# Re-timed side work in the two FFN phases: earlier norms for block 1, gate stages spread over the Vector engine's steps, and the output copy split from its transposes

A Trainium2 kernel in raw Bass, reviewed for correctness before it was run.

## The reference

~~~python
import numpy as np
import jax
import jax.numpy as jnp
def _softmax(x, axis=-1):
    return jax.nn.softmax(x, axis=axis)
def _gelu(x):
    return jax.nn.gelu(x, approximate=True)
def _silu(x):
    return jax.nn.silu(x)
def _sigmoid(x):
    return jax.nn.sigmoid(x)
def _layernorm(x, axis=-1, eps=1e-05):
    m = jnp.mean(x, axis=axis, keepdims=True)
    v = jnp.var(x, axis=axis, keepdims=True)
    return (x - m) / jnp.sqrt(v + eps)
def _scatter_add(tgt, idx, src, axis=0):
    return tgt.at[idx].add(src)
def _segment_sum(src, seg, n):
    return jax.ops.segment_sum(src, seg, n)
kernel_name = 'mk_macaron_d1_jaxref_r8_69a994'
def setup_inputs(seed: int=0):
    np.random.seed(seed)
    _w = jnp.asarray
    def _L0_attn_setup():
        import jax, jax.numpy as jnp
        import numpy as np
        EMBED_DIM = 128
        LAMBDA_INIT = 0.8
        EPS = 1e-05
        key = jax.random.key(seed)
        ks = jax.random.split(key, 8)
        D = EMBED_DIM
        x = jax.random.normal(ks[0], (4, 256, D), dtype=jnp.float32)
        s = 1.0 / np.sqrt(D)
        w_q12 = jax.random.uniform(ks[1], (D, 2 * D), jnp.float32, -s, s)
        w_k12 = jax.random.uniform(ks[2], (D, 2 * D), jnp.float32, -s, s)
        w_v = jax.random.uniform(ks[3], (D, D), jnp.float32, -s, s)
        lambda_q1 = 0.1 * jax.random.normal(ks[4], (D,), jnp.float32)
        lambda_k1 = 0.1 * jax.random.normal(ks[5], (D,), jnp.float32)
        lambda_q2 = 0.1 * jax.random.normal(ks[6], (D,), jnp.float32)
        lambda_k2 = 0.1 * jax.random.normal(ks[7], (D,), jnp.float32)
        return {'x': x, 'w_q12': w_q12, 'w_k12': w_k12, 'w_v': w_v, 'lambda_q1': lambda_q1, 'lambda_k1': lambda_k1, 'lambda_q2': lambda_q2, 'lambda_k2': lambda_k2}
    _L0_attn_in = _L0_attn_setup()
    def _L0_ffn_setup():
        import jax, jax.numpy as jnp
        import numpy as np
        DIM = 128
        INTER = 128
        E = 8
        TOPK = 2
        ROUTE_SCALE = 1.0
        SHARED_INTER = 256
        B, S = (4, 256)
        def _moe_forward(x, gate_w, gate_b, w1, b1, w3, b3, w2, b2, ws1, bs1, ws3, bs3, ws2, bs2):
            Bq, Sq, D = x.shape
            xt = x.reshape(-1, D)
            logits = (xt @ gate_w.T + gate_b).astype(jnp.float32)
            scores = jax.nn.softmax(logits, axis=-1)
            top_w, top_i = jax.lax.top_k(scores, TOPK)
            weights = (top_w * ROUTE_SCALE).astype(x.dtype)
            gate_dense = jnp.sum(jax.nn.one_hot(top_i, E, dtype=x.dtype) * weights[..., None], axis=1)
            def expert(w1e, b1e, w3e, b3e, w2e, b2e):
                h = jax.nn.silu(xt @ w1e.T + b1e) * (xt @ w3e.T + b3e)
                return h @ w2e.T + b2e
            outs = jax.vmap(expert)(w1, b1, w3, b3, w2, b2)
            y = jnp.einsum('etd,te->td', outs, gate_dense)
            z = jax.nn.silu(xt @ ws1.T + bs1) * (xt @ ws3.T + bs3) @ ws2.T + bs2
            return (y + z).reshape(Bq, Sq, D)
        key = jax.random.key(seed)
        ks = jax.random.split(key, 10)
        def w(k, shape, scale=0.02):
            return jax.random.normal(k, shape, jnp.float32) * scale
        return {'x': jax.random.normal(ks[0], (B, S, DIM), jnp.float32), 'gate_w': w(ks[1], (E, DIM)), 'gate_b': jnp.zeros((E,), jnp.float32), 'w1': w(ks[2], (E, INTER, DIM)), 'b1': jnp.zeros((E, INTER), jnp.float32), 'w3': w(ks[3], (E, INTER, DIM)), 'b3': jnp.zeros((E, INTER), jnp.float32), 'w2': w(ks[4], (E, DIM, INTER)), 'b2': jnp.zeros((E, DIM), jnp.float32), 'ws1': w(ks[5], (SHARED_INTER, DIM)), 'bs1': jnp.zeros((SHARED_INTER,), jnp.float32), 'ws3': w(ks[6], (SHARED_INTER, DIM)), 'bs3': jnp.zeros((SHARED_INTER,), jnp.float32), 'ws2': w(ks[7], (DIM, SHARED_INTER)), 'bs2': jnp.zeros((DIM,), jnp.float32)}
    _L0_ffn_in = _L0_ffn_setup()
    _d = {'L0_attn_x': _L0_attn_in['x'], 'L0_attn_w_q12': _L0_attn_in['w_q12'], 'L0_attn_w_k12': _L0_attn_in['w_k12'], 'L0_attn_w_v': _L0_attn_in['w_v'], 'L0_attn_lambda_q1': _L0_attn_in['lambda_q1'], 'L0_attn_lambda_k1': _L0_attn_in['lambda_k1'], 'L0_attn_lambda_q2': _L0_attn_in['lambda_q2'], 'L0_attn_lambda_k2': _L0_attn_in['lambda_k2'], 'L0_ffn_gate_w': _L0_ffn_in['gate_w'], 'L0_ffn_gate_b': _L0_ffn_in['gate_b'], 'L0_ffn_w1': _L0_ffn_in['w1'], 'L0_ffn_b1': _L0_ffn_in['b1'], 'L0_ffn_w3': _L0_ffn_in['w3'], 'L0_ffn_b3': _L0_ffn_in['b3'], 'L0_ffn_w2': _L0_ffn_in['w2'], 'L0_ffn_b2': _L0_ffn_in['b2'], 'L0_ffn_ws1': _L0_ffn_in['ws1'], 'L0_ffn_bs1': _L0_ffn_in['bs1'], 'L0_ffn_ws3': _L0_ffn_in['ws3'], 'L0_ffn_bs3': _L0_ffn_in['bs3'], 'L0_ffn_ws2': _L0_ffn_in['ws2'], 'L0_ffn_bs2': _L0_ffn_in['bs2']}
    _x0 = _d['L0_attn_x']
    _d['L0_attn_x'] = jax.random.normal(jax.random.fold_in(jax.random.key(seed), 1), (1, 2048, 128), dtype=_x0.dtype)
    del _x0
    return _d
def reference(L0_attn_x, L0_attn_w_q12, L0_attn_w_k12, L0_attn_w_v, L0_attn_lambda_q1, L0_attn_lambda_k1, L0_attn_lambda_q2, L0_attn_lambda_k2, L0_ffn_gate_w, L0_ffn_gate_b, L0_ffn_w1, L0_ffn_b1, L0_ffn_w3, L0_ffn_b3, L0_ffn_w2, L0_ffn_b2, L0_ffn_ws1, L0_ffn_bs1, L0_ffn_ws3, L0_ffn_bs3, L0_ffn_ws2, L0_ffn_bs2):
    def _L0_attn_ref(x, w_q12, w_k12, w_v, lambda_q1, lambda_k1, lambda_q2, lambda_k2):
        import jax, jax.numpy as jnp
        import numpy as np
        EMBED_DIM = 128
        LAMBDA_INIT = 0.8
        EPS = 1e-05
        D = x.shape[-1]
        scale = D ** (-0.25)
        q12 = jnp.einsum('bsd,de->bse', x, w_q12)
        k12 = jnp.einsum('bsd,de->bse', x, w_k12)
        q1, q2 = jnp.split(q12, 2, axis=-1)
        k1, k2 = jnp.split(k12, 2, axis=-1)
        v = jnp.einsum('bsd,de->bse', x, w_v)
        attn1 = jnp.einsum('bqd,bkd->bqk', q1, k1) * scale
        attn2 = jnp.einsum('bqd,bkd->bqk', q2, k2) * scale
        lam1 = jnp.exp(jnp.sum(lambda_q1 * lambda_k1))
        lam2 = jnp.exp(jnp.sum(lambda_q2 * lambda_k2))
        lam_full = lam1 - lam2 + LAMBDA_INIT
        diff = jax.nn.softmax(attn1, axis=-1) - lam_full * jax.nn.softmax(attn2, axis=-1)
        out = jnp.einsum('bqk,bkd->bqd', diff, v)
        rms = jnp.sqrt(jnp.mean(out * out, axis=-1, keepdims=True) + EPS)
        return out / rms * (1.0 - LAMBDA_INIT)
    def _L0_ffn_ref(x, gate_w, gate_b, w1, b1, w3, b3, w2, b2, ws1, bs1, ws3, bs3, ws2, bs2):
        import jax, jax.numpy as jnp
        import numpy as np
        DIM = 128
        INTER = 128
        E = 8
        TOPK = 2
        ROUTE_SCALE = 1.0
        SHARED_INTER = 256
        B, S = (4, 256)
        def _moe_forward(x, gate_w, gate_b, w1, b1, w3, b3, w2, b2, ws1, bs1, ws3, bs3, ws2, bs2):
            Bq, Sq, D = x.shape
            xt = x.reshape(-1, D)
            logits = (xt @ gate_w.T + gate_b).astype(jnp.float32)
            scores = jax.nn.softmax(logits, axis=-1)
            top_w, top_i = jax.lax.top_k(scores, TOPK)
            weights = (top_w * ROUTE_SCALE).astype(x.dtype)
            gate_dense = jnp.sum(jax.nn.one_hot(top_i, E, dtype=x.dtype) * weights[..., None], axis=1)
            def expert(w1e, b1e, w3e, b3e, w2e, b2e):
                h = jax.nn.silu(xt @ w1e.T + b1e) * (xt @ w3e.T + b3e)
                return h @ w2e.T + b2e
            outs = jax.vmap(expert)(w1, b1, w3, b3, w2, b2)
            y = jnp.einsum('etd,te->td', outs, gate_dense)
            z = jax.nn.silu(xt @ ws1.T + bs1) * (xt @ ws3.T + bs3) @ ws2.T + bs2
            return (y + z).reshape(Bq, Sq, D)
        return _moe_forward(x, gate_w, gate_b, w1, b1, w3, b3, w2, b2, ws1, bs1, ws3, bs3, ws2, bs2)
    x = L0_attn_x
    x = x + 0.5 * _L0_ffn_ref(_layernorm(x, axis=-1), L0_ffn_gate_w, L0_ffn_gate_b, L0_ffn_w1, L0_ffn_b1, L0_ffn_w3, L0_ffn_b3, L0_ffn_w2, L0_ffn_b2, L0_ffn_ws1, L0_ffn_bs1, L0_ffn_ws3, L0_ffn_bs3, L0_ffn_ws2, L0_ffn_bs2)
    x = x + _L0_attn_ref(_layernorm(x, axis=-1), L0_attn_w_q12, L0_attn_w_k12, L0_attn_w_v, L0_attn_lambda_q1, L0_attn_lambda_k1, L0_attn_lambda_q2, L0_attn_lambda_k2)
    x = x + 0.5 * _L0_ffn_ref(_layernorm(x, axis=-1), L0_ffn_gate_w, L0_ffn_gate_b, L0_ffn_w1, L0_ffn_b1, L0_ffn_w3, L0_ffn_b3, L0_ffn_w2, L0_ffn_b2, L0_ffn_ws1, L0_ffn_bs1, L0_ffn_ws3, L0_ffn_bs3, L0_ffn_ws2, L0_ffn_bs2)
    return x
_drawn_inputs = setup_inputs
def setup_inputs(seed=0):
    import zlib
    import numpy as np
    out = dict(_drawn_inputs(seed))
    spreads = {'L0_ffn_gate_b': (0.0, 0.577),
     'L0_ffn_b1': (0.0, 0.8),
     'L0_ffn_b3': (0.0, 0.8),
     'L0_ffn_b2': (0.0, 0.363),
     'L0_ffn_bs1': (0.0, 0.8),
     'L0_ffn_bs3': (0.0, 0.8),
     'L0_ffn_bs2': (0.0, 0.1)}
    factors = {'L0_attn_lambda_q1': 8.0,
     'L0_attn_lambda_q2': 6.757,
     'L0_attn_lambda_k2': 3.026,
     'L0_ffn_gate_w': 3.004,
     'L0_ffn_w1': 8.0,
     'L0_ffn_w3': 8.0,
     'L0_ffn_w2': 8.0,
     'L0_ffn_ws1': 6.398,
     'L0_ffn_ws3': 6.324,
     'L0_ffn_ws2': 5.778}
    for name, (base, spread) in spreads.items():
        noise = np.random.default_rng([zlib.crc32(name.encode()), seed]).standard_normal(out[name].shape)
        drawn = base * np.exp(spread * noise) if base else spread * noise
        out[name] = jnp.asarray(drawn.astype(out[name].dtype))
    for name, factor in factors.items():
        out[name] = (out[name] * factor).astype(out[name].dtype)
    return out
~~~

## The kernel before

This version passed the check below.

Parts that the change does not touch are left out, as marked.

~~~python
from contextlib import ExitStack
import concourse.bass as bass
from concourse import mybir
from concourse.alu_op_type import AluOpType as ALU
F32 = mybir.dt.float32
F32R = mybir.dt.float32r
ACT = mybir.ActivationFunctionType
AX_X = mybir.AxisListType.X
P = 128
TOP = 2
def macaron(nc, x_in, w_units, cols_in, gate_b, b2_rows, attn_w, lambdas, out):
    T, D = x_in.shape
    E = gate_b.shape[1]
    NT = T // P
    BT = 4
    BLK = BT * P
    NB = NT // BT
    NU = w_units.shape[1] // (3 * P)
    NSH = NU - E
    GT_ = 2
    GRP = GT_ * P
    NG = NT // GT_
    CH = BLK
    NCH = T // CH
    HALF = T // 2
    assert D == P and T == NB * BLK and NCH == 4 and NB * 2 == NG
    SCALE = float(D) ** -0.25
    EPS = 1e-5
    LAMBDA_INIT = 0.8
    LAG = 3
    HR = 4
    WR = 3
    WCH = 2
    NWC = NU // WCH
    ONE, LOW = 2 * E, 32
    GR = LOW + E + 1
    BHI, BLO = 2 * E + 1, E + 1
    with ExitStack() as ctx:
        def sb(name, shape, dt=F32):
            return ctx.enter_context(nc.sbuf_tensor(name, shape, dt))
        def sem(name):
            return ctx.enter_context(nc.semaphore(name))
        WORD = 4
        ARENA = (5 * 2 * BT * GRP + (2 * HR + WR + 1) * BLK + 3 * T) * WORD
# ... lines 45 to 69 left out
        CONSTS = {"exponent": -0.5, "1/D": 1.0 / D, "EPS": EPS}
# ... lines 71 to 100 left out
        CHUNK = 2 * BT * GRP
# ... lines 102 to 123 left out
        slots = [ctx.enter_context(nc.psum_tensor(f"slot{i}", [P, 2 * BLK], F32)) for i in range(2)]
        bank = {i: ctx.enter_context(nc.psum_tensor(f"bank{i}", [P, BLK], F32)) for i in range(4, 8)}
# ... lines 126 to 130 left out
        FFN_TURN, SIDE_TURN = 6, 5
        dt_bank = lambda c: 4 + 2 * (c % 2)
        score_chunk = lambda c: slots[c // 2][:, (c % 2) * CH:(c % 2 + 1) * CH]
        OWN = 1
        SC = 2
        ORDER = 'ABs0123'
        DORDER = '0r1l23mcABe'
        LATE = ("q", "xt", "logits", "o", "gates")
        def diff_done(t, c):
# ... lines 140 to 142 left out
            return diff1_ready, t * each + min(c, SC) - OWN + 1
        dt_chunk = lambda g, c: (0, 5, 6, 4)[c] if g % 2 == 0 else c
        x_in_s = [sem(f"x_in{b}") for b in range(NB)]
        w_in_s = [sem(f"w_in{c}") for c in range(NWC)]
# ... lines 147 to 175 left out
        XT = (0, 1, 0)
        norm_no = lambda ph, b: ph * NB + b
        unit_no = lambda ph, u: (ph // 2) * NB * NU + u
        gated_no = lambda ph, u: (ph // 2) * NB * E + (u // NU) * E + max(u % NU - NSH, 0)
        BATCHES = [(0, 0, BT), (0, BT, BT), (0, 2 * BT, 2 * BT), (2, 0, 2 * BT), (2, 2 * BT, 2 * BT)]
        STAGES = 20
        logits_no = lambda ph, b: (ph // 2) * NB + b
        def released(kind, *at):
            if kind == "xt":
                return xt_low_done, norm_no(*at) + 1
            if kind == "logits":
                return logits_read, logits_no(*at) + 1
            if kind == "gates":
                return gates_t_done, (at[0] // 2) * NB + at[1] + 1
            if kind == "out":
# ... lines 191 to 193 left out
            done = {"a": a_low_done, "v": v_low_done, "q": q_low_done, "o": o_tok_done}[kind]
            return done, (at[0] if at else 0) + 1
        def turned_behind(t, f):
            d = t - 2 + f
            return d, ((2 * (1 - f), 2 * (1 - f) + 1) if 0 <= d < NT else ())
        def attention_side(t, f):
            if (t, f) == (0, 0):
                yield "v", NB - 1
            n = 2 * t + f
            if n % 4 == 0 and n // 4 + 1 < NG:
                yield "q", n // 4 + 1
            g, r = divmod(n - 10, 4)
            for kind, at in (("o", 0), ("add_a", 1), ("add_b", 2)):
                gg = g if r == at else -1
                if 0 <= gg < NG:
                    yield kind, gg
            b, r = divmod(n - 16, 8)
            for kind, at in (("norm_a", 0), ("norm_b", 1), ("xt", 3), ("logits", 5)):
                if r == at and 0 <= b < NB:
                    yield kind, 2, b
            first = n - 30
            if first == 0:
                yield "stages", 3, 0, 2
                yield "exp", 3
            if 1 <= first <= 2:
                yield "stages", 3, 9 * first - 7, 9 * first + 2
            if first == 3:
                yield "gates", 2, 0
                yield "gates", 2, 1
        def side(ph, s):
            if ph == 0:
                for k, lo, hi, at in ((0, 2, 10, 0), (0, 10, STAGES, 1), (1, 2, 7, 6), (1, 7, 12, 7),
                                      (1, 12, 17, 8), (1, 17, STAGES, 9), (2, 2, 5, 11), (2, 5, 8, 12),
                                      (2, 8, 11, 13), (2, 11, 14, 14), (2, 14, 17, 15), (2, 17, STAGES, 16)):
                    if s == at:
                        yield "stages", k, lo, hi
                if s in (1, 3, 5):
                    yield "weights", (s + 3) // 2
                if s == 4:
                    yield "lambda_sums",
                if s == 12:
                    yield "attention_weights",
                if s == 20:
                    yield "a",
                for kind, at in (("norm_a", 0), ("norm_b", 1), ("xt", 2), ("logits", 3)):
                    bb, rr = divmod(s - at, 2)
                    if rr == 0 and 1 <= bb < NB:
                        yield kind, 0, bb
                for k, at in ((1, 5), (2, 10)):
                    if s == at:
                        yield "stages", k, 0, 2
                        yield "exp", k
                for b, at in enumerate((1, 9, 17, 18)):
                    if s == at:
                        yield "gates", 0, b
            if ph == 2:
                if s <= 13:
                    t, f = divmod(2 * NT + s, 2)
                    yield "attention", t, f
                if s == 13:
                    yield "stages", 4, 0, 2
                    yield "exp", 4
                if 14 <= s <= 19:
                    yield "stages", 4, 3 * (s - 14) + 2, 3 * (s - 14) + 5
                if s in (20, 21):
                    yield "gates", 2, s - 18
            for kind, at in (("out", 0), ("norm_a", 1), ("norm_b", 2), ("xt", 3)):
                b, r = divmod(s - NU - LAG - at, NU)
                if r == 0 and 0 <= b < NB and (at == 0 or ph == 0):
                    yield (kind, ph, b) if at == 0 else (kind, 1, b)
            if ph == 0:
                if s in (40, 41, 44):
                    yield "v", (40, 41, 44).index(s)
                if s == 42:
                    yield "q", 0
        FFN_STEPS = {0: NB * NU + LAG + 3, 2: NB * NU + LAG + 1}
        block = ctx.enter_context(nc.Block())
        @block.tensor
        def _(pe):
            last_use = {}
            def bank_free(i):
                if i in last_use:
                    pe.wait_ge(*released(*last_use[i]))
            def use(i, *name):
                bank_free(i)
                use_at[name] = len(use_at), i
                last_use[i] = name
                return bank[i]
            def three(o_ap, stationary, moving, start=True, stop=True):
                (sh, sl), (mh, ml) = stationary, moving
                nc.tensor.matmul(o_ap, sh, mh, start=start, stop=False)
                nc.tensor.matmul(o_ap, sl, mh, start=False, stop=False)
                return nc.tensor.matmul(o_ap, sh, ml, start=False, stop=stop)
            def turn(ps, src, n):
                for j in range(n):
                    last = nc.tensor.transpose(ps[:, j * P:(j + 1) * P], src(j), ident[:])
                last.then_inc(turn_full, 1)
# ... lines 291 to 293 left out
            def xt_parts(ph, a, n):
                return xt_high[XT[ph]][:, a:a + n], xt_low[XT[ph]][:, a:a + n]
            def side_work(i, kind, *at):
                if kind == "xt":
                    ps = use(i, "xt", *at)
                    pe.wait_ge(xn_ready, norm_no(*at) + 1)
                    turn(ps, lambda j: xn[:, j, :], BT)
                if kind == "logits":
                    ph, b = at
                    ps = use(i, "logits", *at)
                    wait_xt(ph, b)
                    for j in range(BT):
                        last = three(ps[:, j * E:(j + 1) * E], xt_parts(ph, (b * BT + j) * P, P), (gw_high[:], gw_low[:]))
                    last.then_inc(turn_full, 1)
                if kind == "gates":
                    ph, b = at
                    ps = use(i, "gates", *at)
                    k = [k for k, (p, t0, n) in enumerate(BATCHES) if p == ph and t0 <= b * BT < t0 + n][0]
                    pe.wait_ge(gate_rows_ready, k + 1)
                    turn(ps, lambda j: gate_rows[:, (b * BT + j) * GR:(b * BT + j) * GR + P], BT)
                if kind == "out":
                    ps = use(i, "out", *at)
                    pe.wait_ge(out_s_done, (at[0] // 2) * NB + at[1] + 1)
                    turn(ps, lambda j: out_s[:, j * P:(j + 1) * P], BT)
                if kind == "a":
                    ps = use(i, "a")
# ... lines 320 to 347 left out
            def ffn(ph):
                for s in range(FFN_STEPS[ph]):
                    b, e = divmod(s, NU)
                    n = unit_no(ph, s)
                    if s < NB * NU:
                        xt_block = xt_parts(ph, b * BLK, BLK)
                        if ph == 0 and b == 0 and e % WCH == 0:
                            pe.wait_ge(w_low_done, e // WCH + 1)
                        if e == 0:
                            wait_xt(ph, b)
                        if ph == 2 and s < 2:
                            pe.wait_ge(exp_done, NCH * (2 * NT - 1) + s + 1)
                        elif n >= 2:
# ... lines 361 to 382 left out
                    if 0 <= r < NB * NU:
# ... lines 384 to 386 left out
                        if re == 0:
# ... lines 388 to 390 left out
                            elif (ph, rb) == (2, 1):
                                pe.wait_ge(gated_done, gated_no(2, NU))
                            elif ob >= 2:
                                pe.wait_ge(out_s_done, ob - 1)
# ... lines 395 to 405 left out
            def scores(t, h):
                g = (t // GT_) % 2
                a = h * GRP + (t % GT_) * P
                if h == 0 and t % GT_ == 0:
                    pe.wait_ge(q_high_done, t // GT_ + 1)
                    pe.wait_ge(q_low_done, t // GT_ + 1)
                for c in range(NCH):
                    if 2 * t + h >= 1:
                        pe.wait_ge(exp_done, NCH * (2 * t + h - 1) + c + 1)
                    if (t, h, c) == (0, 0, 2):
                        side_work(FFN_TURN, "xt", 1, NB - 1)
                    if (t, h, c) == (0, 0, 3):
                        wait_xt(1, NB - 1)
# ... lines 419 to 436 left out
            def attention_half(i, t, f):
                d, chunks = turned_behind(t, f)
                for c in chunks:
                    ps = use(dt_bank(c), "dt", d, c)
                    pe.wait_ge(*diff_done(d, c))
                    turn(ps, lambda j: p_rows[:, d % 2, (BT * c + j) * P:(BT * c + j + 1) * P], BT)
                g, c = divmod(2 * t + f - 6, NCH)
                if 0 <= g < NG:
                    times_v(g, c)
                for work in attention_side(t, f):
                    if work[0] == "o":
                        pe.wait_ge(o_s_done, work[1] + 1)
                    side_work(i, *work)
            pe.wait_ge(pool_const, 2)
            side_work(FFN_TURN, "xt", 0, 0)
            pe.wait_ge(gw_low_done, 1)
            side_work(FFN_TURN, "logits", 0, 0)
            ffn(0)
            for t in range(NT):
# ... lines 456 to 464 left out
        def _(act):
# ... lines 466 to 470 left out
            def side_work(kind, *at):
                if kind == "weights":
                    weights(*at)
                if kind == "attention_weights":
                    act.wait_ge(aw_in_s, 16)
                    copy(aw_high[:], aw_raw[:]).then_inc(aw_high_done, 1)
                if kind == "xt":
                    ph, b = at
                    ps = turned(act, "xt", ph, b)
                    copy(xt_high[XT[ph]][:, b * BLK:(b + 1) * BLK], ps[:]).then_inc(xt_high_done, 1)
                if kind == "exp":
                    k, = at
                    _, t0, n = BATCHES[k]
                    act.wait_ge(z_ready, k + 1)
                    nc.scalar.activation(ez[:, t0:t0 + n, :], z[:, t0:t0 + n, :], ACT.Exp).then_inc(ez_done, 1)
                    if k == 1:
                        act.wait_ge(lam_ready, 1)
                        nc.scalar.activation(lam_e[:], lam_s[:], ACT.Exp).then_inc(lam_exp, 1)
                if kind == "gates":
                    ph, b = at
                    ps = turned(act, "gates", ph, b)
                    if (ph, b) == (0, 0):
                        act.wait_ge(cleared, 2)
                    copy(gates_t[0:GR, b * BLK:(b + 1) * BLK], ps[0:GR, :]).then_inc(gates_t_done, 1)
                if kind == "a":
                    ps = turned(act, "a")
                    copy(a_high[:].rearrange("p h c -> p (h c)"), ps[:, 0:2 * P], scale=SCALE).then_inc(a_high_done, 1)
                if kind == "out":
                    ph, b = at
                    ob = (ph // 2) * NB + b
                    act.wait_ge(out_full, ob + 1)
                    if ob:
                        act.wait_ge(ffn_added, ob)
                    copy(out_s[:], bank[out_bank(b)][:], scale=0.5).then_inc(out_s_done, 1)
                if kind == "v":
                    b, = at
                    ps = turned(act, "v", b)
                    copy(v_high[:, b * BT:(b + 1) * BT, :], ps[:].rearrange("p (t d) -> p t d", t=BT)).then_inc(v_high_done, 1)
                if kind == "q":
                    g, = at
                    ps = turned(act, "q", g)
                    copy(q_high[:, g % 2, :], ps[:]).then_inc(q_high_done, 1)
                if kind == "o":
                    g, = at
                    ps = turned(act, "o", g)
                    if g:
                        act.wait_ge(attn_added, g)
                    copy(o_tok[:].rearrange("p t d -> p (t d)"), ps[:, 0:GRP]).then_inc(o_tok_done, 1)
                    act.wait_ge(o_tok_done, g + 1)
# ... lines 520 to 526 left out
            def ffn(ph):
                for s in range(FFN_STEPS[ph]):
                    n = unit_no(ph, s)
                    if s < NB * NU:
                        act.wait_ge(h1_full, n + 1)
                        if n >= 2:
                            act.wait_ge(prod_done, n - 1)
                        if (ph, s) == (2, 0):
                            act.wait_ge(turn_full, use_at["dt", NT - 2, 1][0] + 1)
                        nc.scalar.activation(silu_s(n), ps_h1(n), ACT.Silu, bias=b1(s % NU)).then_inc(silu_done, 1)
                    r = s - 1
                    if 0 <= r < NB * NU:
                        rn = unit_no(ph, r)
                        if r % NU < NSH:
                            act.wait_ge(prod_done, rn + 1)
                        else:
                            act.wait_ge(gated_done, gated_no(ph, r) + 1)
                        if rn >= HR:
                            act.wait_ge(second_done, rn - HR + 1)
                        copy(h_high(rn), gated(rn)).then_inc(h_high_done, 1)
                    for work in side(ph, s):
                        side_work(*work)
            def dt_copy(t, c):
                ps = turned(act, "dt", t, c)
                q = slice((t % GT_) * P, (t % GT_ + 1) * P)
                copy(dt_parts[:, dt_chunk(t // GT_, c), 0, :, q], ps[:].rearrange("p (k q) -> p k q", k=BT)).then_inc(dt_high_done, 1)
            def exp(t, h, k):
                if t >= NT:
                    return
                if k == 0:
                    act.wait_ge(neg_m_ready, 2 * t + h + 1)
                if h == 0 and t >= 2:
                    act.wait_ge(turn_full, use_at["dt", t - 2, k][0] + 1)
                if h == 1 and t >= 1:
                    act.wait_ge(*diff_done(t - 1, k))
                keys = slice(k * CH, (k + 1) * CH)
                nc.scalar.activation(p_rows[:, 2 if h else t % 2, keys], score_chunk(k),
                                     ACT.Exp, bias=neg_m[:, t % 2, h:h + 1],
                                     accum_out=sums[:, t % 2, h, k:k + 1]).then_inc(exp_done, 1)
            def attention_half(t, f):
                def scale_p2():
                    if f == 0 and 1 <= t <= NT:
                        keys = slice(SC * CH, T)
                        act.wait_ge(neg_c_ready, t)
# ... lines 571 to 573 left out
                for k in ORDER:
                    if k == "s":
                        scale_p2()
                    elif k in "AB":
                        for c in chunks["AB".index(k):][:1]:
                            dt_copy(d, c)
                    else:
                        exp(t, f, int(k))
                g, c = divmod(2 * t + f - 6, NCH)
                if 0 <= g < NG and c == NCH - 1:
                    act.wait_ge(o_full, g + 1)
                    if g:
# ... lines 586 to 589 left out
            act.wait_ge(cols_in_s, 16)
            copy(gw_high[:], cols[:, 2 * NU:2 * NU + E]).then_inc(gw_high_done, 1)
            weights(0)
            weights(1)
# ... lines 594 to 606 left out
        def _(pool):
# ... lines 608 to 616 left out
            pool.wait_ge(cleared, 1)
            for i, first in enumerate((0, E)):
                if i:
                    pool.wait_ge(pool_const, 6)
                nc.gpsimd.affine_select(out=pick[:], in_=raw(pick[:]), compare_op=ALU.not_equal, fill=1.0, base=-first,
                                        pattern=[[-1, E], [0, P]], channel_multiplier=1).then_inc(pool_const, 1)
            count = [0]
# ... lines 624 to 638 left out
            def weights(c):
                pool.wait_ge(w_high_done, c + 1)
                u = slice(c * WCH, (c + 1) * WCH)
                low(w_low[:, u, :, :], w_raw[:, u, :, :], w_high[:, u, :, :]).then_inc(w_low_done, 1)
            def side_work(kind, *at):
                if kind == "norm_a":
                    k = norm_no(*at)
                    pool.wait_ge(ve_ready, k + 1)
# ... lines 647 to 669 left out
            def attention_half(t, f):
                if f == 0 and 1 <= t <= NT:
                    i = (t - 1) % 2
                    pool.wait_ge(neg_c_ready, t)
# ... lines 674 to 679 left out
                    if SC < NCH:
                        pool.wait_ge(scaled_done, t)
                        keys = slice(SC * CH, T)
                        nc.gpsimd.tensor_tensor(p_rows[:, i, keys], p_rows[:, i, keys], p_rows[:, 2, keys],
                                                ALU.add).then_inc(diff1_ready, 1)
                for work in attention_side(t, f):
                    side_work(*work)
            def ffn(ph):
                for s in range(FFN_STEPS[ph]):
                    r = s - 1
                    if 0 <= r < NB * NU:
                        rn = unit_no(ph, r)
                        pool.wait_ge(h_high_done, rn + 1)
                        low(h_low(rn), gated(rn), h_high(rn)).then_inc(h_low_done, 1)
                    for work in side(ph, s):
                        side_work(*work)
            pool.wait_ge(pool_const, 3)
            side_work("norm_a", 0, 0)
            pool.wait_ge(gw_high_done, 1)
            low(gw_low[:], cols[:, 2 * NU:2 * NU + E], gw_high[:]).then_inc(gw_low_done, 1)
            weights(0)
            weights(1)
            ffn(0)
            for t in range(NT):
                for f in range(2):
                    attention_half(t, f)
            ffn(2)
        @block.vector
        def _(dve):
            count = [0]
            last_of = {}
            def did(chain, ins):
                count[0] += 1
                ins.then_inc(dve_chain, 1)
                last_of[chain] = count[0]
            def after(chain):
                dve.wait_ge(dve_chain, last_of[chain])
            def low(dst, src, high):
                return nc.vector.tensor_tensor(dst, src, raw(high), ALU.subtract)
            def best(part, src, top, marks, sel):
                n = src.shape[1]
                over = top.unsqueeze(2).to_broadcast([P, n, E])
                ranks = rank[:].unsqueeze(1).to_broadcast([P, n, E])
# ... lines 723 to 730 left out
                return nc.vector.tensor_tensor(sel, marks, over, ALU.is_equal)
            def gate_stage(k, i):
                ph, t0, n = BATCHES[k]
                a, b, z_, ez_, hi = (m[:, t0:t0 + n, :] for m in (g1, g2, z, ez, g_high))
                top = gs[:, t0:t0 + n]
                over = top.unsqueeze(2).to_broadcast([P, n, E])
# ... lines 737 to 762 left out
                if i == 18:
                    did("gate", nc.vector.tensor_copy(hi, a))
                if i == 19:
                    rows = gate_rows[:, t0 * GR:(t0 + n) * GR].rearrange("p (t r) -> p t r", r=GR)
                    nc.vector.tensor_copy(rows[:, :, 0:E], raw(hi))
                    nc.vector.tensor_copy(rows[:, :, LOW:LOW + E], raw(hi))
                    nc.vector.tensor_tensor(rows[:, :, E:2 * E], a, raw(hi), ALU.subtract).then_inc(gate_rows_ready, 1)
            def side_work(kind, *at):
                if kind == "norm_a":
                    ph, b = at
                    if ph == 0:
# ... lines 774 to 786 left out
                    nc.vector.tensor_scalar(ve[:], mv[:, :, 1], EPS, None, ALU.add).then_inc(ve_ready, 1)
                if kind == "norm_b":
                    ph, b = at
                    k = norm_no(ph, b)
# ... lines 791 to 796 left out
                    last.then_inc(xn_ready, 1)
                if kind == "xt":
                    ph, b = at
                    tok = slice(b * BLK, (b + 1) * BLK)
                    ps = turned(dve, "xt", ph, b)
                    dve.wait_ge(xt_high_done, norm_no(ph, b) + 1)
                    low(xt_low[XT[ph]][:, tok], ps[:], xt_high[XT[ph]][:, tok]).then_inc(xt_low_done, 1)
                if kind == "logits":
                    ph, b = at
                    ps = turned(dve, "logits", ph, b)
                    if (ph, b) == (0, 0):
                        dve.wait_ge(gb_in_s, 16)
                    nc.vector.tensor_tensor(g1[:, b * BT:(b + 1) * BT, :], ps[:, 0:BT * E].rearrange("p (t e) -> p t e", e=E),
                                            gb[:].unsqueeze(1).to_broadcast([P, BT, E]), ALU.add).then_inc(logits_read, 1)
                if kind == "stages":
                    k, lo, hi = at
                    if (k, lo) == (0, 2):
                        dve.wait_ge(pool_const, 4)
                    for i in range(lo, hi):
                        gate_stage(k, i)
                if kind == "lambda_sums":
                    dve.wait_ge(lam_in_s, 16)
# ... lines 819 to 836 left out
                if kind == "v":
                    b, = at
                    ps = turned(dve, "v", b)
                    dve.wait_ge(v_high_done, b + 1)
                    low(v_low[:, b * BT:(b + 1) * BT, :], ps[:].rearrange("p (t d) -> p t d", t=BT),
                        v_high[:, b * BT:(b + 1) * BT, :]).then_inc(v_low_done, 1)
                if kind == "q":
                    g, = at
                    ps = turned(dve, "q", g)
                    dve.wait_ge(q_high_done, g + 1)
                    low(q_low[:, g % 2, :], ps[:], q_high[:, g % 2, :]).then_inc(q_low_done, 1)
                if kind == "add_b":
                    g, = at
                    dve.wait_ge(factor_ready, g + 1)
                    dve.wait_ge(o_tok_done, g + 1)
                    for j in range(GT_):
                        xj = x[:, g * GT_ + j, :]
                        last = nc.vector.scalar_tensor_tensor(xj, o_tok[:, j, :], f3[:, j:j + 1], xj, ALU.mult, ALU.add)
                    last.then_inc(attn_added, 1)
                if kind == "attention":
                    attention_half(*at)
            def ffn(ph):
                for s in range(FFN_STEPS[ph]):
                    n = unit_no(ph, s)
                    if s < NB * NU:
                        b, e = divmod(s, NU)
                        g = gated_no(ph, s)
                        dve.wait_ge(h3_full, n + 1)
                        dve.wait_ge(silu_done, n + 1)
                        if e < NSH and n >= WR:
                            dve.wait_ge(h_low_done, n - WR + 1)
                        nc.vector.scalar_tensor_tensor(gated(n) if e < NSH else prod_s(n), ps_h3(n), b3(e), silu_s(n),
                                                       ALU.add, ALU.mult).then_inc(prod_done, 1)
                        if e >= NSH:
                            dve.wait_ge(prod_done, n + 1)
                            dve.wait_ge(gb_full, g + 1)
                            if n >= WR:
                                dve.wait_ge(h_low_done, n - WR + 1)
                            nc.vector.tensor_tensor(gated(n), bank[gate_bank(ph, b)][:], prod_s(n), ALU.mult).then_inc(gated_done, 1)
                    for work in side(ph, s):
                        side_work(*work)
            def dt_low_part(t, c):
                q = slice((t % GT_) * P, (t % GT_ + 1) * P)
                k = dt_chunk(t // GT_, c)
                ps = turned(dve, "dt", t, c)
                dve.wait_ge(dt_high_done, NCH * t + c + 1)
                low(dt_parts[:, k, 1, :, q], ps[:].rearrange("p (k q) -> p k q", k=BT),
                    dt_parts[:, k, 0, :, q]).then_inc(dt_low_done, 1)
            def chunk_max(t, h, c):
                if c == 0 and 2 * t + h:
                    dve.wait_ge(neg_m_ready, 2 * t + h)
                dve.wait_ge(scores_full, NCH * (2 * t + h) + c + 1)
                did("max", nc.vector.tensor_reduce(maxes[:, c:c + 1], score_chunk(c), AX_X, ALU.max))
            def row_max(t, h):
                after("max")
                nc.vector.tensor_reduce(neg_m[:, t % 2, h:h + 1], maxes[:], AX_X, ALU.max, negate=True).then_inc(neg_m_ready, 1)
            def ratio(t):
                i = t % 2
                dve.wait_ge(exp_done, NCH * 2 * (t + 1))
                did("combine", nc.vector.tensor_reduce(total[:], sums[:, i, :, :], AX_X, ALU.add))
                after("combine")
                did("combine", nc.vector.reciprocal(r2[:], total[:, 1:2]))
                nc.vector.reciprocal(r1[:, t:t + 1], total[:, 0:1])
# ... lines 900 to 907 left out
            def attention_half(t, f):
                new = f == 0 and 1 <= t <= NT
                d, chunks = turned_behind(t, f)
                for k in DORDER:
                    if k in "0123" and t < NT:
                        chunk_max(t, f, int(k))
                    if k == "m" and t < NT:
                        row_max(t, f)
                    if k == "r" and new:
                        ratio(t - 1)
                    if k == "c" and new:
                        combine(t - 1)
                    if k == "A":
# ... lines 921 to 924 left out
                            dt_low_part(d, c)
                    if k in "el":
                        if k == "l":
                            tt, ff = divmod(2 * t + f - 1, 2)
                        else:
                            tt, ff = t, f
                        if tt >= 0 and (t < NT or k == "e"):
                            for work in attention_side(tt, ff):
                                if (work[0] in LATE) == (k == "l"):
                                    side_work(*work)
                if t >= NT:
                    for work in attention_side(t, f):
                        if work[0] in LATE:
                            side_work(*work)
            nc.vector.memset(raw(pick[:]), 0.0).then_inc(cleared, 1)
            nc.vector.memset(raw(gates_t[:]), 0.0).then_inc(cleared, 1)
            for e in range(E):
                last = nc.vector.memset(rank[:, e:e + 1], float(E - e))
            did("gate", last)
            side_work("norm_a", 0, 0)
            side_work("norm_b", 0, 0)
            side_work("xt", 0, 0)
            dve.wait_ge(b2_high_done, 2)
            low(b2_st[LOW:LOW + BLO, :], b2_raw[LOW:LOW + BLO, :], b2_high[LOW:LOW + BLO, :]).then_inc(b2_low_done, 1)
            side_work("logits", 0, 0)
            side_work("stages", 0, 0, 2)
            ffn(0)
            side_work("xt", 1, NB - 1)
            for t in range(NT):
                for f in range(2):
                    attention_half(t, f)
            for work in attention_side(NT - 1, 1):
                if work[0] in LATE:
                    side_work(*work)
            ffn(2)
        @block.sync
        def _(sp):
            x_rows = x_in.rearrange("(t p) d -> p t d", p=P)
            out_rows = out.rearrange("(t p) d -> p t d", p=P)
            w_rows = w_units.rearrange("p (u k c) -> p u k c", k=3, c=P)
            load_x = lambda b: sp.dma_start(xb(b), x_rows[:, b * BT:(b + 1) * BT, :]).then_inc(x_in_s[b], 16)
            def load_weights(c):
                sp.dma_start(w_raw[:, c * WCH:(c + 1) * WCH, :, :], w_rows[:, c * WCH:(c + 1) * WCH, :, :]).then_inc(w_in_s[c], 16)
            load_x(0)
            sp.dma_start(cols[:], cols_in).then_inc(cols_in_s, 16)
            load_weights(0)
            sp.dma_start(gb[:], gate_b[0, :].partition_broadcast(P)).then_inc(gb_in_s, 16)
            load_weights(1)
            sp.dma_start(b2_raw[0:BHI, :], b2_rows[0:BHI, :]).then_inc(b2_in_s, 16)
            sp.dma_start(b2_raw[LOW:LOW + BLO, :], b2_rows[BHI:BHI + BLO, :]).then_inc(b2_in_s, 16)
            for b in range(1, NB):
                load_x(b)
            for c in range(2, NWC):
                load_weights(c)
            sp.dma_start(lam_in[:], lambdas.partition_broadcast(P)).then_inc(lam_in_s, 16)
            sp.dma_start(aw_raw[:], attn_w.rearrange("p (k c) -> p k c", c=P)).then_inc(aw_in_s, 16)
            for b in range(NB):
                sp.wait_ge(ffn_added, NB + b + 1)
                sp.dma_start(out_rows[:, b * BT:(b + 1) * BT, :], xb(b)).then_inc(out_stored, 16)
            sp.wait_ge(out_stored, 16 * NB)
def kernel(L0_attn_x, L0_attn_w_q12, L0_attn_w_k12, L0_attn_w_v, L0_attn_lambda_q1, L0_attn_lambda_k1,
           L0_attn_lambda_q2, L0_attn_lambda_k2, L0_ffn_gate_w, L0_ffn_gate_b, L0_ffn_w1, L0_ffn_b1, L0_ffn_w3,
           L0_ffn_b3, L0_ffn_w2, L0_ffn_b2, L0_ffn_ws1, L0_ffn_bs1, L0_ffn_ws3, L0_ffn_bs3, L0_ffn_ws2, L0_ffn_bs2):
    import numpy as np
    import concourse.bacc as bacc
    from concourse.bass_utils import run_bass_kernel_spmd
    B, T, D = L0_attn_x.shape
    S = L0_ffn_ws1.shape[0] // P
    as_np = lambda a: np.asarray(a)
    first = np.concatenate([as_np(L0_ffn_ws1).reshape(S, P, D), as_np(L0_ffn_w1)]).transpose(2, 0, 1)
    third = np.concatenate([as_np(L0_ffn_ws3).reshape(S, P, D), as_np(L0_ffn_w3)]).transpose(2, 0, 1)
    second = np.concatenate([as_np(L0_ffn_ws2).reshape(D, S, P).transpose(1, 0, 2), as_np(L0_ffn_w2)]).transpose(2, 0, 1)
    w_units = np.stack([first, third, second], axis=2).reshape(P, -1)
    b1 = np.concatenate([as_np(L0_ffn_bs1).reshape(S, P), as_np(L0_ffn_b1)]).T
    b3 = np.concatenate([as_np(L0_ffn_bs3).reshape(S, P), as_np(L0_ffn_b3)]).T
# ... lines 1000 to 1005 left out
    ins = {"x_in": as_np(L0_attn_x).reshape(T, D), "w_units": w_units, "cols_in": cols,
           "gate_b": as_np(L0_ffn_gate_b)[None, :], "b2_rows": b2_rows, "attn_w": attn_w, "lambdas": lambdas}
    ins = {k: np.ascontiguousarray(a) for k, a in ins.items()}
    nc = bacc.Bacc("TRN2", target_bir_lowering=False, num_devices=1)
    args = [nc.dram_tensor(k, a.shape, mybir.dt.from_np(a.dtype), kind="ExternalInput").ap() for k, a in ins.items()]
    result = nc.dram_tensor("result", (T, D), F32, kind="ExternalOutput").ap()
# ... lines 1012 to 1015 left out
~~~

## The change

The change evens out the side work that runs beside the expert loop. Block 1's input is loaded and normalised in the preamble, the norms, logits and gates of the later blocks get their own step tables (`FIRST_NORMS`, `FIRST_GATES`), and the routing stages are issued one at a time between the Vector engine's products through `spread_stages`. The scaled copy of each output block becomes its own item `out_s`, issued, for blocks 0 to 2, two steps before the transposes that need it, so that TensorE does not stall on ScalarE. The arithmetic is meant to stay the same.

~~~diff
--- before.py
+++ after.py
@@ -221,52 +221,60 @@
                 yield "gates", 2, 0
                 yield "gates", 2, 1
         def side(ph, s):
             if ph == 0:
-                for k, lo, hi, at in ((0, 2, 10, 0), (0, 10, STAGES, 1), (1, 2, 7, 6), (1, 7, 12, 7),
-                                      (1, 12, 17, 8), (1, 17, STAGES, 9), (2, 2, 5, 11), (2, 5, 8, 12),
-                                      (2, 8, 11, 13), (2, 11, 14, 14), (2, 14, 17, 15), (2, 17, STAGES, 16)):
-                    if s == at:
-                        yield "stages", k, lo, hi
+                if s < 2:
+                    yield "stages", 0, (2, 10)[s], (10, STAGES)[s]
                 if s in (1, 3, 5):
                     yield "weights", (s + 3) // 2
                 if s == 4:
                     yield "lambda_sums",
                 if s == 12:
                     yield "attention_weights",
-                if s == 20:
+                if s == A_STEP:
                     yield "a",
-                for kind, at in (("norm_a", 0), ("norm_b", 1), ("xt", 2), ("logits", 3)):
-                    bb, rr = divmod(s - at, 2)
-                    if rr == 0 and 1 <= bb < NB:
-                        yield kind, 0, bb
-                for k, at in ((1, 5), (2, 10)):
+                for b, steps in FIRST_NORMS.items():
+                    if s in steps:
+                        yield ("norm_a", "norm_b", "xt", "logits")[steps.index(s)], 0, b
+                for k, at in ((1, FIRST_NORMS[1][3]), (2, FIRST_NORMS[3][3])):
                     if s == at:
                         yield "stages", k, 0, 2
                         yield "exp", k
-                for b, at in enumerate((1, 9, 17, 18)):
-                    if s == at:
-                        yield "gates", 0, b
+                if s in FIRST_GATES:
+                    yield "gates", 0, FIRST_GATES.index(s)
             if ph == 2:
                 if s <= 13:
                     t, f = divmod(2 * NT + s, 2)
                     yield "attention", t, f
                 if s == 13:
                     yield "stages", 4, 0, 2
                     yield "exp", 4
-                if 14 <= s <= 19:
-                    yield "stages", 4, 3 * (s - 14) + 2, 3 * (s - 14) + 5
-                if s in (20, 21):
-                    yield "gates", 2, s - 18
-            for kind, at in (("out", 0), ("norm_a", 1), ("norm_b", 2), ("xt", 3)):
-                b, r = divmod(s - NU - LAG - at, NU)
-                if r == 0 and 0 <= b < NB and (at == 0 or ph == 0):
-                    yield (kind, ph, b) if at == 0 else (kind, 1, b)
+                if s in (21, 23):
+                    yield "gates", 2, 2 + (s - 21) // 2
+            for b in range(NB):
+                first = NU * (b + 1) + LAG
+                steps = (first, first + 2, first + 2, first + 4, first + 6)
+                if b == NB - 1:
+                    steps = (first, first, first + 1, first + 2)
+                for kind, at in zip(("out_s", "out", "norm_a", "norm_b", "xt"), steps):
+                    if s == at and kind in ("out_s", "out"):
+                        yield kind, ph, b
+                    elif s == at and ph == 0:
+                        yield kind, 1, b
             if ph == 0:
                 if s in (40, 41, 44):
                     yield "v", (40, 41, 44).index(s)
                 if s == 42:
                     yield "q", 0
+        def spread_stages(ph, s, place):
+            for k, first in SPREAD[ph]:
+                i = 4 * (s - first) + place + 2
+                if 2 <= i < STAGES:
+                    yield k, i
+        A_STEP = 31
+        FIRST_NORMS = {1: (-1, -1, 0, 3), 2: (2, 4, 6, 8), 3: (5, 7, 9, 13)}
+        FIRST_GATES = (1, 11, 21, 23)
+        SPREAD = {0: ((1, 5), (2, 15)), 2: ((4, 15),)}
         FFN_STEPS = {0: NB * NU + LAG + 3, 2: NB * NU + LAG + 1}
         block = ctx.enter_context(nc.Block())
         @block.tensor
         def _(pe):
@@ -494,9 +502,9 @@
                     copy(gates_t[0:GR, b * BLK:(b + 1) * BLK], ps[0:GR, :]).then_inc(gates_t_done, 1)
                 if kind == "a":
                     ps = turned(act, "a")
                     copy(a_high[:].rearrange("p h c -> p (h c)"), ps[:, 0:2 * P], scale=SCALE).then_inc(a_high_done, 1)
-                if kind == "out":
+                if kind == "out_s":
                     ph, b = at
                     ob = (ph // 2) * NB + b
                     act.wait_ge(out_full, ob + 1)
                     if ob:
@@ -697,8 +705,9 @@
             side_work("norm_a", 0, 0)
             pool.wait_ge(gw_high_done, 1)
             low(gw_low[:], cols[:, 2 * NU:2 * NU + E], gw_high[:]).then_inc(gw_low_done, 1)
             weights(0)
+            side_work("norm_a", 0, 1)
             weights(1)
             ffn(0)
             for t in range(NT):
                 for f in range(2):
@@ -854,28 +863,35 @@
                         last = nc.vector.scalar_tensor_tensor(xj, o_tok[:, j, :], f3[:, j:j + 1], xj, ALU.mult, ALU.add)
                     last.then_inc(attn_added, 1)
                 if kind == "attention":
                     attention_half(*at)
+            def gate_stages(ph, s, place):
+                for k, i in spread_stages(ph, s, place):
+                    gate_stage(k, i)
             def ffn(ph):
                 for s in range(FFN_STEPS[ph]):
                     n = unit_no(ph, s)
                     if s < NB * NU:
                         b, e = divmod(s, NU)
                         g = gated_no(ph, s)
+                        gate_stages(ph, s, 0)
                         dve.wait_ge(h3_full, n + 1)
                         dve.wait_ge(silu_done, n + 1)
                         if e < NSH and n >= WR:
                             dve.wait_ge(h_low_done, n - WR + 1)
                         nc.vector.scalar_tensor_tensor(gated(n) if e < NSH else prod_s(n), ps_h3(n), b3(e), silu_s(n),
                                                        ALU.add, ALU.mult).then_inc(prod_done, 1)
+                        gate_stages(ph, s, 1)
                         if e >= NSH:
                             dve.wait_ge(prod_done, n + 1)
                             dve.wait_ge(gb_full, g + 1)
                             if n >= WR:
                                 dve.wait_ge(h_low_done, n - WR + 1)
                             nc.vector.tensor_tensor(gated(n), bank[gate_bank(ph, b)][:], prod_s(n), ALU.mult).then_inc(gated_done, 1)
+                        gate_stages(ph, s, 2)
                     for work in side(ph, s):
                         side_work(*work)
+                    gate_stages(ph, s, 3)
             def dt_low_part(t, c):
                 q = slice((t % GT_) * P, (t % GT_ + 1) * P)
                 k = dt_chunk(t // GT_, c)
                 ps = turned(dve, "dt", t, c)
@@ -942,11 +958,13 @@
                 last = nc.vector.memset(rank[:, e:e + 1], float(E - e))
             did("gate", last)
             side_work("norm_a", 0, 0)
             side_work("norm_b", 0, 0)
+            side_work("norm_a", 0, 1)
             side_work("xt", 0, 0)
             dve.wait_ge(b2_high_done, 2)
             low(b2_st[LOW:LOW + BLO, :], b2_raw[LOW:LOW + BLO, :], b2_high[LOW:LOW + BLO, :]).then_inc(b2_low_done, 1)
+            side_work("norm_b", 0, 1)
             side_work("logits", 0, 0)
             side_work("stages", 0, 0, 2)
             ffn(0)
             side_work("xt", 1, NB - 1)
@@ -967,13 +985,14 @@
                 sp.dma_start(w_raw[:, c * WCH:(c + 1) * WCH, :, :], w_rows[:, c * WCH:(c + 1) * WCH, :, :]).then_inc(w_in_s[c], 16)
             load_x(0)
             sp.dma_start(cols[:], cols_in).then_inc(cols_in_s, 16)
             load_weights(0)
+            load_x(1)
             sp.dma_start(gb[:], gate_b[0, :].partition_broadcast(P)).then_inc(gb_in_s, 16)
             load_weights(1)
             sp.dma_start(b2_raw[0:BHI, :], b2_rows[0:BHI, :]).then_inc(b2_in_s, 16)
             sp.dma_start(b2_raw[LOW:LOW + BLO, :], b2_rows[BHI:BHI + BLO, :]).then_inc(b2_in_s, 16)
-            for b in range(1, NB):
+            for b in range(2, NB):
                 load_x(b)
             for c in range(2, NWC):
                 load_weights(c)
             sp.dma_start(lam_in[:], lambdas.partition_broadcast(P)).then_inc(lam_in_s, 16)
~~~

## The check

The check is the build for the chip, then a run in the instruction-level simulator with its race detector on. The run must end, and the outputs must be finite and agree with the reference within bounds. The ways it can end:

A. it passes
B. a data race: two accesses to the same memory (SBUF, PSUM or DRAM) that nothing orders, a PSUM bank conflict among them
C. a semaphore race: a wait that different increments can meet, or an increment or clear that is not ordered with a wait and can change what the wait sees
D. deadlock or hang: instructions wait on each other for ever, whether the build finds the cycle, the simulator stops, or the run times out
E. NaN or inf turns up in an output or on the way
F. wrong values: finite, but they differ from the reference by more than the check allows
G. a read of memory that was never written or still holds another tile's data, or an access out of bounds
H. the build refuses the kernel: no space, an operand or instruction that the hardware rules do not allow, or a check of the builder such as low-precision accumulation
I. the chip stops the program with an error

## The review, before the run

All four compute engines walk the same `side(ph, s)`. An item that waits on another engine must therefore not be placed before the item that satisfies it, if the engine of that item needs, to get there, anything the blocked engine issues later. The moved items are checked in that light.

**Least trusted: `exp` of batch 1 against `lambda_sums`.**
- ScalarE's `exp` handler has a second half: `if k == 1: act.wait_ge(lam_ready, 1)`, followed by `lam_e = Exp(lam_s)`.
- `lam_s` comes from the Vector engine's `lambda_sums`, still placed by `if s == 4`. Its body is partly hidden, but its visible first line is a Vector wait on `lam_in_s`, so `lam_ready` is taken to be raised there.
- Before, `exp` 1 sat at s = 5, one step after the sums. Now it sits at `FIRST_NORMS[1][3]`, which is 3, one step before them.

Tracing both engines:
- ScalarE, step 3: it issues the silu of unit 3 and `h_high` of unit 2, then enters the side work. `z_ready >= 2` is met by the Vector engine's step 3 (`logits` 0,1 and `stages` 1,0,2). It then stops at `lam_ready >= 1`, which is still 0.
- Vector, step 4: before any side work it runs `dve.wait_ge(silu_done, n + 1)` with n = 4, so it needs 5 silus.
- ScalarE has issued units 0 to 3, so `silu_done` stays at 4. The fifth silu opens ScalarE's step 4, behind the blocked wait.
- `lambda_sums` follows the unit 4 product in the Vector engine's step 4 and is never reached.

ScalarE waits for Vector step 4, and Vector step 4 waits for ScalarE step 4. Slack elsewhere cannot break the cycle. TensorE and Pool then starve on `prod_done` and `h_high_done`.

**Preamble.**
- Vector runs `norm_b` 0,0, `norm_a` 0,1, `xt` 0,0, `norm_b` 0,1. `xn` is rewritten only after `xt` 0,0 has waited for TensorE's transposes, so that reuse is ordered.
- `ve` is rewritten after `norm_b` 0,0, which must wait for Pool's result made from the old `ve`. Pool's next result waits for `ve_ready >= 2`, raised behind `norm_b` 0,0 in Vector order.
- `mv` is rewritten on the engine that read it. Part of `norm_a` is hidden, so a small race risk remains.
- Pool's `norm_a` 0,1 sits behind `weights(0)`, which needs only DMA and ScalarE copies. There is no cycle here.
- SP loads each x block once: 0, 1, then `range(2, NB)`.

**Turn bank.**
- Each use waits for the previous use's release. The order at the start is `xt` 0,0, `logits` 0,0, `xt` 0,1 (s = 0), `gates` 0,0 (s = 1), `logits` 0,1 (s = 3).
- The consumers take these in the same order, so this is safe.

**Gate stages.**
- `i = 4 * (s - first) + place + 2` covers stages 2 to 19 once each.
- Batch 1 runs at s = 5 to 9, before its gates at 11. Batch 2 runs at 15 to 19, before 21 and 23.
- Batch 4 runs at 15 to 19 of the last phase, before 21 and 23.
- Units 12, 22 and 32 first need gates, so for units 12 and 22 the margin of one step matches block 0's, and for unit 32 it is wider.

**Output split.**
- `out_s` falls at 13, 23, 33 and 43. `out` falls at 15, 25, 35 and 43.
- `out_s` is rewritten only after `ffn_added >= ob`, raised at least 8 steps earlier.
- TensorE's wait on `out_s_done` for bank reuse comes at step 23 for `ob` = 2, after `out_s` at 13.
- At step 15 `out` is yielded before `norm_a`. Block 3 stops at `norm_b` (45), and its `xt` keeps its old place in the attention part.

**Numerics and shapes.** No operand, dtype or shape changes, and the arithmetic keeps its order within each chain.

A 0.03, B 0.03, C 0.01, D 0.90, E 0.005, F 0.01, G 0.005, H 0.005, I 0.005

Forecast: D.

## The result

The version deadlocked.

~~~text
DeadlockException: Deadlock detected!
simulate(): machine quiescent with 12 timeline(s) still parked — deadlock:
  core 0 I-183: parked on DeviceAcquire { device: Engine { engine: PE, component: WAIT_STAGE }, role: OTHER, parts: DeviceParts { mask: 65535, mode: 0 } }
  core 0 I-183: parked on SemWait { wait: SyncWait { sync_type: semaphore, id: 140, ant_name: Some("gated_done"), wait_mode: sem_ge_imm, wait_value: Some(3), wait_reg: None }, receive_overhead_ns: 29 }
  core 0 I-185: parked on DeviceAcquire { device: Engine { engine: PE, component: WAIT_STAGE }, role: OTHER, parts: DeviceParts { mask: 65535, mode: 0 } }
  core 0 I-3155: parked on SemWait { wait: SyncWait { sync_type: semaphore, id: 154, ant_name: Some("lam_ready"), wait_mode: sem_ge_imm, wait_value: Some(1), wait_reg: None }, receive_overhead_ns: 8 }
  core 0 I-3157: parked on DeviceAcquire { device: Engine { engine: Activation, component: WAIT_STAGE }, role: OTHER, parts: DeviceParts { mask: 65535, mode: 0 } }
  core 0 I-4318: parked on SemWait { wait: SyncWait { sync_type: semaphore, id: 141, ant_name: Some("h_high_done"), wait_mode: sem_ge_imm, wait_value: Some(4), wait_reg: None }, receive_overhead_ns: 35 }
  core 0 I-4320: parked on DeviceAcquire { device: Engine { engine: Pool, component: WAIT_STAGE }, role: OTHER, parts: DeviceParts { mask: 65535, mode: 0 } }
  core 0 I-4322: parked on DeviceAcquire { device: Engine { engine: Pool, component: WAIT_STAGE }, role: OTHER, parts: DeviceParts { mask: 65535, mode: 0 } }
  core 0 I-4324: parked on DeviceAcquire { device: Engine { engine: Pool, component: WAIT_STAGE }, role: OTHER, parts: DeviceParts { mask: 65535, mode: 0 } }
  core 0 I-5021: parked on SemWait { wait: SyncWait { sync_type: semaphore, id: 138, ant_name: Some("silu_done"), wait_mode: sem_ge_imm, wait_value: Some(5), wait_reg: None }, receive_overhead_ns: 7 }
  core 0 I-5024: parked on DeviceAcquire { device: Engine { engine: DVE, component: WAIT_STAGE }, role: OTHER, parts: DeviceParts { mask: 65535, mode: 0 } }
  core 0 I-6692: parked on SemWait { wait: SyncWait { sync_type: semaphore, id: 146, ant_name: Some("ffn_added"), wait_mode: sem_ge_imm, wait_value: Some(5), wait_reg: None }, receive_overhead_ns: 0 }
  Core 0: DVE waits for ACT, ACT waits for DVE.
  Core 0: DVE is stuck at I-5021 (TensorScalarPtr, kernel.py:881): silu_done (Sem138) is 4 and must be >= 5. ACT I-3158 (Activation, kernel.py:544) would add 1, but comes 3 instructions after I-3155, where ACT is stuck; 75 more instructions would add to it.
[cut]
~~~

## The repair

A later version passed the same check. Against the failing version:

~~~diff
--- before.py
+++ after.py
@@ -485,19 +485,19 @@
                 if kind == "xt":
                     ph, b = at
                     ps = turned(act, "xt", ph, b)
                     copy(xt_high[XT[ph]][:, b * BLK:(b + 1) * BLK], ps[:]).then_inc(xt_high_done, 1)
                 if kind == "exp":
                     k, = at
                     _, t0, n = BATCHES[k]
                     act.wait_ge(z_ready, k + 1)
                     nc.scalar.activation(ez[:, t0:t0 + n, :], z[:, t0:t0 + n, :], ACT.Exp).then_inc(ez_done, 1)
-                    if k == 1:
+                    if k == 2:
                         act.wait_ge(lam_ready, 1)
                         nc.scalar.activation(lam_e[:], lam_s[:], ACT.Exp).then_inc(lam_exp, 1)
                 if kind == "gates":
                     ph, b = at
                     ps = turned(act, "gates", ph, b)
                     if (ph, b) == (0, 0):
                         act.wait_ge(cleared, 2)
                     copy(gates_t[0:GR, b * BLK:(b + 1) * BLK], ps[0:GR, :]).then_inc(gates_t_done, 1)
                 if kind == "a":
~~~

## Why

**The lines.** ScalarE's `exp` item carries a second job on one batch: `if k == 1:`, then `act.wait_ge(lam_ready, 1)` and an activation that writes the `Exp` of `lam_s` to `lam_e`. The Vector engine's `lambda_sums` item feeds it, and that item is still placed by `if s == 4:`. The change moved `exp` 1 from step 5 to `FIRST_NORMS[1][3]`, which is 3. The consumer now stands one step before its producer.

**ScalarE in code order.** In the first FFN phase the unit number equals the step.
- Steps 0 to 3 issue the silus of units 0 to 3, so `silu_done` reaches 4.
- Step 3 then copies `h_high` of unit 2 and does its side work: `weights` 3, then `exp` 1.
- Inside `exp` 1 the wait on `z_ready` passes, and the wait `lam_ready >= 1` follows.
- The fifth silu opens step 4, behind that wait.

**Vector engine in code order.**
- Step 3 makes the products of unit 3, then `logits` 0,1 and the first two stages of batch 1.
- Step 4 issues no spread stage, because batch 1 starts at step 5.
- It then runs `dve.wait_ge(silu_done, n + 1)` with n = 4.
- `lambda_sums` comes after the unit 4 products, in the side work of that step.

So ScalarE is held before step 4 by a value the Vector engine gives in the side work of its step 4. The Vector engine is held at the start of step 4 by ScalarE's step 4 silu. The tool shows the same two ends: I-3155 parked on `lam_ready >= 1`, and I-5021 with `silu_done` at 4 needing 5. It adds that the silu, I-3158, "comes 3 instructions after I-3155, where ACT is stuck".

**The other parked engines follow from this.**
- Pool waits for `h_high_done` 4. The fourth copy, unit 3's, lies in ScalarE's step 4, after the fifth silu.
- TensorE waits for `gated_done` 3. Units 2 and 3 gave two, and the third is unit 4's.
- SP's wait for `ffn_added` 5 is its first output store, `NB + b + 1` with b = 0.

**Why the version before ran.** With `exp` 1 at step 5, ScalarE had issued the silu of unit 4 before the lambda wait. The Vector engine could therefore finish step 4 and reach the sums.

**The repair.** Its one changed line is `if k == 2:`. Batch 2's `exp` sits at `FIRST_NORMS[3][3]`, which is 13. By then ScalarE has issued the silus of units 0 to 13, and the Vector engine's path to step 4 needs only the first five. The wait on `lam_ready` remains and the producer is now earlier in every engine's order. This is a cure and does not silence the check. The other lines of the hunk are context.

Since the passing version differs by this line alone, the earlier load of block 1, the spread stages and the `out_s` split did not cause the failure. Moving `lambda_sums` to step 2 or earlier might also work (not run). It would make the Vector engine wait sooner on `lam_in_s`, whose load is next to last in SP's input list.

**Not settled.** The body of `lambda_sums` is partly left out, so the line that raises `lam_ready` is not seen. The tool's "ACT waits for DVE" and the repair both point to it. The TensorE line that waits for `gated_done` to reach 3 is likewise left out; the one that is printed is guarded by `(ph, rb) == (2, 1)` and belongs to the last phase.

## On a chip

The fault would hang a chip too, because the two waits are instructions of the program and neither increment can be reached. This rests on the code and on the Trainium skill: its PSUM page gives the ScalarE and VectorE queues as strict FIFO, and "Debugging Trainium Hangs" lists an unsatisfiable set of semaphore waits as a cause of kernel-level hangs. No chip run is shown.

## The review in hindsight

The review forecast D and named the cycle the tool reports. The deciding step was to read the new index as a number, "Now it sits at `FIRST_NORMS[1][3]`, which is 3", and to set it against `if s == 4`. It then counted silus on both engines: 4 issued, 5 needed. It was also right not to stop at the reversed order. It showed that the Vector engine's own step 4 wait needs the silu behind ScalarE's blocked wait, which turns a delay into a cycle.

It inferred from the visible first line of `lambda_sums`, a wait on `lam_in_s`, that `lam_ready` is raised in the partly hidden body, and said so. The result agrees with that.

One detail was off. It wrote that TensorE would "starve on `prod_done`", while the tool shows TensorE on `gated_done` at 3. That does not touch the cause.

The failing run stopped in the preamble's wake, at ScalarE's step 3 and the Vector engine's step 4, so it says nothing on the review's findings of safety on the spread gate stages and the output split. The later version, which differs by one line, passed the check with all of them in place.

## What to carry to other kernels

When side work is moved to new steps, list every wait inside each moved item, including one guarded by an index such as `if k == 1`, and compare its step with the step of the item that raises the semaphore. If the consumer now comes first, follow the producer's engine to that point and see whether it needs, directly or through a third engine, anything the blocked engine issues later. One step too early can be enough for a deadlock when both engines also pace each other through the main loop.
